# A change to a kernel

A Trainium2 kernel in raw Bass. Each change is traced through the code before it is run; then its result is given, and at the end why.

## The inputs

From the reference program:

~~~python
kernel_name = 'mk_decoder_postln_d2_seqx_r4_91c077'
~~~

The reference program's inputs, by name, type and shape:

~~~text
x: float32 [8, 256, 512]
ctx_2048: float32 [8, 256, 512]
mask_BxSxS2_ff0: float32 [8, 256, 256]
L0_attn_Wq: float32 [512, 2048]
L0_attn_Wk: float32 [512, 1024]
L0_attn_Wv: float32 [512, 1024]
L0_attn_Wg: float32 [512, 8]
L0_attn_Wc: float32 [2048, 512]
L0_attn_bc: float32 [512]
L0_ffn_w_router: float32 [512, 128]
L0_ffn_w_gate: float32 [512, 2048]
L0_ffn_w_up: float32 [512, 2048]
L0_ffn_w_down: float32 [256, 512]
L0_ffn_amplitudes: float32 [128, 8, 2]
L0_ffn_expert_scale: float32 [128]
L0_ffn_shared_w_gate: float32 [512, 512]
L0_ffn_shared_w_up: float32 [512, 512]
L0_ffn_shared_w_down: float32 [512, 512]
L1_attn_Wq: float32 [512, 512]
L1_attn_Wk: float32 [128, 512]
L1_attn_Wv: float32 [128, 512]
L1_attn_memory: float32 [128, 128]
L1_attn_memory_norm: float32 [128, 1]
L1_attn_memory_weight: float32 [1]
L1_xattn_wq: float32 [512, 512]
L1_xattn_bq: float32 [512]
L1_xattn_wk: float32 [512, 512]
L1_xattn_bk: float32 [512]
L1_xattn_wv: float32 [512, 512]
L1_xattn_bv: float32 [512]
L1_xattn_wo: float32 [512, 512]
L1_xattn_bo: float32 [512]
L1_ffn_router_w: float32 [8, 512]
L1_ffn_down_w: float32 [8, 16, 512]
L1_ffn_up_w: float32 [8, 512, 16]
~~~

## The kernel

This version passes the check below. Parts that the changes do not touch are left out, as marked.

~~~python
from contextlib import ExitStack
import numpy as np
import concourse.bass as bass
from concourse import mybir
F32 = mybir.dt.float32
F32R = mybir.dt.float32r
BF16 = mybir.dt.bfloat16
I32 = mybir.dt.int32
ALU = mybir.AluOpType
ACTF = mybir.ActivationFunctionType
AX = mybir.AxisListType
NT = 16
# ... lines 13 to 18 left out
        self.sem, self.base, self.by = sem, base, by
# ... lines 20 to 47 left out
class Kit:
# ... lines 49 to 65 left out
    def flag(self, name, n, by=1):
        f = Flag(self.sem(name), self.told.get(name, 0), by)
# ... lines 68 to 113 left out
        self.K, self.tiles, self.by_act, self.after = K, list(tiles), by_act, after
# ... lines 115 to 233 left out
    before = [0] + [NT + 8 * k for k in range(6)]
# ... lines 235 to 1073 left out
def experts0(K, apart):
# ... lines 1075 to 1108 left out
        base, q = 80 * (p // 2), p % 2
# ... lines 1110 to 1148 left out
    def banks():
        for tick in range(first, last):
# ... lines 1151 to 1153 left out
            if tick < 159:
                for v in out_at.get(tick, ()):
                    R.use(("e_out", v), 1, o_add.upto(v + 1), among=among)
            for v in flip_at.get(tick, ()):
                R.use(("e_flip", v), 1, u_lo.upto(v + 1), among=among)
            if tick >= 159:
                for v in out_at.get(tick, ()):
# ... lines 1161 to 1174 left out
    def tensor(e):
# ... lines 1176 to 1264 left out
        for tick in range(first, last):
# ... lines 1266 to 1270 left out
            if tick < 159:
                for v in out_at.get(tick, ()):
                    out(v)
            for v in flip_at.get(tick, ()):
                flip(v)
            if tick >= 159:
                for v in out_at.get(tick, ()):
# ... lines 1278 to 1289 left out
    def scalar(e):
        for tick in range(first, last):
# ... lines 1292 to 1319 left out
            for v in flip_at.get(tick, ()):
# ... lines 1321 to 1354 left out
    def vector(e):
# ... lines 1356 to 1404 left out
        def add_out(tick):
            for v in out_at.get(tick, ()):
# ... lines 1407 to 1411 left out
        for tick in range(first, last):
# ... lines 1413 to 1423 left out
            for v in flip_at.get(tick, ()):
# ... lines 1425 to 1489 left out
                last_.then_inc(w_lo.sem, 1)
            if tick in down_at:
                k, c = down_at[tick], (2, 4, 0)[down_at[tick]]
                e.wait_ge(*d_hi.upto(k + 1))
                for a in (0, 1):
                    last_ = e.tensor_tensor(DL[:, c + a, :], dst[:, a, :], DH[:, c + a, :].bitcast(F32), ALU.subtract)
                last_.then_inc(d_lo.sem, 1)
            yield
    def sync(e):
        def fetch(w):
            k = w % 10
            if k < 2:
                for a, name in enumerate(("sgate", "sup")):
                    e.dma_start(sg[:, :, 256 * a:256 * a + 256], d[name][:, :, 256 * k:256 * k + 256]).then_inc(in_w.sem, 16)
            else:
                e.dma_start(sg[:, :, :], d["gu"][k - 2]).then_inc(in_w.sem, 16)
        def down(k):
            c = (2, 4, 0)[k]
            e.dma_start(dst[:, :, :], d["wd"][:, c:c + 2, :]).then_inc(in_d.sem, 16)
        for tick in range(first, last):
            if tick == first:
                for x in second_half:
                    e.wait_ge(*x)
                e.dma_start(dst[:, :, :].rearrange("p a c -> p (a c)")[:, 0:512].rearrange("p (k c) -> p k c", k=KC),
                            d["wr"]).then_inc(in_r.sem, 16)
                fetch(0)
            if tick == -4:
                e.wait_ge(*r_hi.upto(1))
                e.wait_ge(*r_lo.upto(1))
                down(0)
                e.wait_ge(*w_lo.upto(1))
                fetch(1)
            if tick == -2:
                for x in old:
                    e.wait_ge(*x)
                e.dma_start(am[:, :, :], d["amp"]).then_inc(in_am.sem, 16)
                e.dma_start(es[:, :], d["es"].rearrange("(n a) -> n a", a=1)).then_inc(in_am.sem, 16)
            if tick in down_at and down_at[tick] < 2:
                e.wait_ge(*d_lo.upto(down_at[tick] + 1))
                down(down_at[tick] + 1)
            if tick >= 0 and tick in split_at and split_at[tick] < 19:
                e.wait_ge(*w_lo.upto(split_at[tick] + 1))
                fetch(split_at[tick] + 1)
            yield
    K.late, K.loadable, K.past_tiles, K.last_split = norms[2:], K.cross_ends, last, max(split_at) + 1
    K.early = (*K.cross_ends, w_lo.upto(20), d_lo.upto(3), r_mm.upto(4), t_mm.upto(152))
    K.ends = (o_mm.upto(48), u_hi.upto(48), o_add.upto(48), t_add.upto(112), w_lo.upto(20), d_lo.upto(3), t_mul.upto(U), *K.cross_ends)
    return Stage(last - first, banks, tensor, scalar, vector, gpsimd, sync)
def attention1(K):
    nc, d, PS, xN, idF = K.nc, K.d, K.PS, K.xN, K.idF
    J, B = 16, 8
    ends, came, late, loadable, early = K.ends, list(K.tx), K.late, K.loadable, K.early
    W = Places(K, 0)
    WH, WL = W("aWH", [128, KC, 768], F32R), W("aWL", [128, KC, 768], F32R)
    wst = K.nc.alloc_sbuf_tensor_at("awst", [128, KC, 768], F32, offset=W.at)
    XH, XL = [], []
    for i in range(2):
        XH.append(W(f"aXH{i}", [128, KC, 256], F32R))
        XL.append(W(f"aXL{i}", [128, KC, 256], F32R))
    QH = [W(f"aQH{i}", [128, 2, 256], F32R) for i in range(2)]
    QL = [W(f"aQL{i}", [128, 2, 256], F32R) for i in range(2)]
    KH, KL, vT = W("aKH", [128, 256], F32R), W("aKL", [128, 256], F32R), W("avT", [128, 256])
    qr = [W(f"aqr{i}", [128, 2, 256]) for i in range(2)]
    e1, sgm = [W("ae0", [128, 2, 256])], [W("sgm0", [128, 2, 256])]
    qs, ks = [W("aqs0", [128, 4, 2, 256], F32R)], [W("aks0", [128, 4, 256], F32R)]
    V = [W("aV0", [128, 2, 8, 32])]
    mw, w1, w0 = W("amw", [128, 1]), W("aw1", [128, 1]), W("aw0", [128, 1])
    mem = W("mem", [128, 130])
    M = [W(f"aM{i}", [128, 2, 16]) for i in range(2)]
    rc, rm = W("arc", [128, 2, 16, 1]), W("arm", [128, 2, 2, 1])
    assert W.at <= K.floor + 44160 + 32768
    qs += [W(f"aqs{i}", [128, 4, 2, 256], F32R) for i in (1, 2, 3)]
    e1.append(W("ae1", [128, 2, 256]))
    sgm.append(W("sgm1", [128, 2, 256]))
    PT = W("aPT", [128, 8, 2, 512])
    ks += [W(f"aks{i}", [128, 4, 256], F32R) for i in (1, 2)]
    V += [W(f"aV{i}", [128, 2, 8, 32]) for i in (1, 2)]
    nT = W("anT", [128, 2, 512])
    mh, ml = W("amh", [16, 256], F32R), W("aml", [16, 256], F32R)
    oN, am = W("aoN", [128, 2, 2, 8, 16]), W("aam", [128, 2, 2, 128])
# ... lines 1570 to 1581 stand in the diff
        put(base - 4, 4, "rows", j)
        for g in (0, 1):
            put(base + 4 * g + 5, 3, "pv", j, g)
        for lag, what in ((11, "fin"), (14, "n1"), (15, "n2"), (16, "n3"), (17, "n4")):
            put(base + lag, 7, what, j)
    put(-27, 7, "gate", 0)
    for i in range(10):
        put(8 * J - 28 + 2 * i, 8, "next_load", 0, i)
    for i in (0, 1):
        put(8 * J - 14 + 4 * i, 8, "next_split", 0, i)
    for p in (0, 1):
        for i in range(4):
            if p:
                put(10 + i, 7, "late_tile", p, i)
            put(5 + 12 * p + i, 7, "late_apply", p, i)
        put(3 + 12 * p, 7, "late_stats", p)
        put(4 + 12 * p, 7, "late_root", p)
    for n in range(11):
        put(-34 + n // 2, 5, "split", 0, n)
    first, alone, last = min(at), -17, max(at) + 1
    plan = [(slot, [what for _, _, what in sorted(at.get(slot, ()), key=lambda x: x[:2])]) for slot in range(first, last)]
    in_w, in_mem, in_mw = K.dma("dma_w"), K.dma("dma_mem", 3), K.dma("dma_mem_weight")
    in_k = [K.dma("dma_stack_k%d" % y, 6 * (3 - y // 2)) for y in range(3)]
    in_q = [K.dma("dma_stack_q%d" % z, 24) for z in range(4)]
    r_in = K.dma("dma_rows_in", 4 * J)
    w_hi, w_lo = K.flag("act_w_hi", 11), K.flag("pool_w_lo", 11)
    g_exp, g_out = K.flag("act_gate", 1), K.flag("dve_gates", 3)
    cleared, ones = K.flag("pool_cleared", 6), K.flag("pool_ones", 3)
    x_mm, x_hi, x_lo = K.flag("pe_turned", B), K.flag("act_x_hi", B), K.flag("dve_x_lo", B)
    k_mm, k_hi, k_lo = K.flag("pe_keys", B), K.flag("act_k_hi", B), K.flag("dve_k_lo", B)
    u_mm, v_in = K.flag("pe_project", B), K.flag("dve_values", B)
    v_mm, v_out = K.flag("pe_values", B), K.flag("act_values", B)
    q_mm, q_raw, q_hi, q_lo = (K.flag("pe_qk", 2 * J), K.flag("act_q", 2 * J), K.flag("act_q_hi", 2 * J),
                               K.flag("pool_q_lo", J))
    l_min, l_max, l_exp, l_out = K.flag("pool_min", J), K.flag("pool_max", J), K.flag("act_elu", J), K.flag("pool_elu", J)
    e_mm, e_out = K.flag("pe_memory", J), K.flag("dve_memory", J)
    s_mm, s_max = K.flag("pe_scores", 8 * J), K.flag("dve_max", 8 * J)
    m_mm, m_hi, m_lo = K.flag("pe_max_turned", J), K.flag("act_max_hi", J), K.flag("dve_max_lo", J)
    t_mm, t_exp = K.flag("pe_scores_turned", 8 * J), K.flag("act_exp", 8 * J)
    p_mm, p_out = K.flag("pe_attended", 2 * J), K.flag("act_attended", 2 * J)
    f_mm, f_out = K.flag("pe_fin", J), K.flag("dve_quotient", J)
    added = K.flag("pool_added", 4 * J)
    blocks = [(4, 0), (4, 1), (5, None)] + [(m, h) for m in range(4) for h in (0, 1)]
    nth, of_tile, n_added = {}, {}, 0
    R, rooms = K.rooms, K.rooms.of
    norms = {}
    for what, j, i in (step for _, slot in plan for step in slot):
        bt = j // 2
        if what in ("fin", "memory"):
            for q in (0, 1):
                n_added += 1
                nth[what, j, q] = n_added, of_tile.get(2 * bt + q)
                of_tile[2 * bt + q] = n_added
                K.tx[2 * bt + q] = (added.upto(n_added),)
        elif what == "n1" and j % 2 and j < 15:
            norms[j] = Norm(K, (j - 1, j), False)
    norms[15] = Norm(K, (14, 15), True)
    def banks():
        for _, slot in plan:
            for what, j, i in slot:
                bt = j // 2
                if what == "turn_hi":
                    R.take(("a_turn", bt), 2)
                elif what == "turn_lo":
                    R.give(("a_turn", bt), 2, x_lo.upto(bt + 1))
                elif what == "key":
                    R.use(("a_key", bt), 1, k_lo.upto(bt + 1))
                elif what == "value":
                    R.use(("a_value", bt), 1, v_in.upto(bt + 1))
                elif what == "query":
                    R.use(("a_query", j, i), 1, q_hi.upto(2 * j + i + 1))
                elif what == "value_turn":
                    R.use(("a_value_turn", bt), 1, v_out.upto(bt + 1))
                elif what == "scores":
                    R.use(("a_s", j, i), 2, s_max.upto(8 * j + i + 1))
                elif what == "rows":
                    R.use(("a_m", j), 1, m_lo.upto(j + 1), pack=True)
                elif what == "turned":
                    R.use(("a_t", j, i), 2, t_exp.upto(8 * j + i + 1))
                elif what == "pv":
                    R.use(("a_pv", j, i), 1, p_out.upto(2 * j + i + 1), pack=True)
                elif what in ("fin", "memory"):
# ... lines 1664 to 1673 left out
    def tensor(e):
# ... lines 1675 to 1680 left out
        for at_slot, slot in plan:
            if at_slot in (-28, alone):
                for w in early if at_slot == -28 else ends:
                    e.wait_ge(*w)
            for what, j, i in slot:
# ... lines 1686 to 1709 left out
                elif what == "query":
# ... lines 1711 to 1723 left out
                elif what == "memory":
# ... lines 1725 to 1791 left out
    def scalar(e):
        for w in loadable:
            e.wait_ge(*w)
        for at_slot, slot in plan:
            if at_slot in (-28, alone):
                for w in early if at_slot == -28 else ends:
                    e.wait_ge(*w)
            for what, j, i in slot:
# ... lines 1800 to 1820 left out
                elif what == "query":
# ... lines 1822 to 1866 left out
    def vector(e):
        step = K.steps(e, "dve_step")
        for at_slot, slot in plan:
            if at_slot in (-28, alone):
                for w in early if at_slot == -28 else ends:
                    e.wait_ge(*w)
            for what, j, i in slot:
# ... lines 1874 to 1881 left out
                elif what == "gate":
                    e.wait_ge(*g_exp.upto(1))
                    step(e.tensor_scalar(w1[:, :], w1[:, :], 1.0, None, ALU.add))
                    e.reciprocal(w1[:, :], w1[:, :]).then_inc(g_out.sem, 1)
                    e.wait_ge(*g_out.upto(1))
                    e.tensor_scalar(w0[:, :], w1[:, :], -1.0, 1.0, ALU.mult, ALU.add).then_inc(g_out.sem, 1)
                    e.wait_ge(*in_mem.upto(3))
                    e.tensor_scalar(mem[:, 0:128], mem[:, 0:128], w1[:, 0:1], None, ALU.mult).then_inc(g_out.sem, 1)
                elif what == "late_tile":
                    late[j].early(e, step, i, i + 1)
                elif what == "late_stats":
                    late[j].stats(e, step, 4)
                    late[j].seed(e, step)
                elif what == "late_root":
                    late[j].newton(e, step)
                    late[j].hand_over(e)
                elif what == "key":
                    b = rooms["a_key", bt][0]
                    if bt:
                        e.wait_ge(*in_k[(bt - 1) % 3].upto(6 * ((bt - 1) // 3 + 1)))
                    e.wait_ge(*k_hi.upto(bt + 1))
                    e.tensor_tensor(KL[:, :], PS[:, b, 0:256], KH[:, :].bitcast(F32), ALU.subtract).then_inc(k_lo.sem, 1)
                elif what == "value":
                    if bt:
                        e.wait_ge(*v_mm.upto(bt))
                    e.wait_ge(*u_mm.upto(bt + 1))
                    e.tensor_copy(vT[:, :], PS[:, rooms["a_value", bt][0], 0:256]).then_inc(v_in.sem, 1)
                elif what == "memory":
                    b = rooms["a_memory", j][0]
                    if j:
                        e.wait_ge(*added.upto(nth["memory", j - 1, 1][0]))
                    e.wait_ge(*e_mm.upto(j + 1))
                    v = PS[:, b:b + 2, :].rearrange("p q (a c) -> p q a c", a=2)
                    step(e.reciprocal(rm[:, :, :, :], v[:, :, :, 128:129]))
                    e.tensor_tensor(am[:, :, :, :], v[:, :, :, 0:128], rm[:, :, :, :].broadcast_to([128, 2, 2, 128]),
                                    ALU.mult).then_inc(e_out.sem, 1)
                elif what == "scores":
                    b = rooms["a_s", j, i][0]
                    if j >= 2 and i == 0:
                        e.wait_ge(*m_mm.upto(j - 1))
                    e.wait_ge(*s_mm.upto(8 * j + i + 1))
                    e.tensor_reduce(M[j % 2][:, :, :].rearrange("x q (h c) -> x h q c", h=2)[:, :, :, i],
                                    PS[:, b:b + 2, :].rearrange("p h (q k) -> p h q k", q=2), AX.X,
                                    ALU.max).then_inc(s_max.sem, 1)
                elif what == "rows":
                    b = rooms["a_m", j][0]
                    e.wait_ge(*m_hi.upto(j + 1))
                    if j:
                        e.wait_ge(*r_in.upto(4 * j))
                    e.scalar_tensor_tensor(out=ml[:, :], in0=PS[0:16, b, 0:256], scalar=-1.0, in1=mh[:, :].bitcast(F32),
                                           op0=ALU.mult, op1=ALU.subtract).then_inc(m_lo.sem, 1)
                elif what == "fin":
                    b = rooms["a_fin", j][0]
                    if j:
                        e.wait_ge(*added.upto(nth["fin", j - 1, 1][0]))
                    e.wait_ge(*f_mm.upto(j + 1))
                    v = PS[:, b:b + 2, :].rearrange("p q (h c) -> p q h c", c=32)
                    step(e.reciprocal(rc[:, :, :, :], v[:, :, :, 16:17]))
                    e.tensor_tensor(oN[:, :, :, :, :].rearrange("p q a h c -> p q (a h) c"), v[:, :, :, 0:16],
                                    rc[:, :, :, :].broadcast_to([128, 2, 16, 16]), ALU.mult).then_inc(f_out.sem, 1)
                elif j in norms and j < 15:
                    if what == "n1":
                        norms[j].stats(e, step)
                    elif what == "n2":
                        norms[j].seed(e, step)
                    elif what == "n3":
                        norms[j].newton(e, step)
                    elif what == "n4":
                        norms[j].apply_dve(e)
            yield
    def gpsimd(e):
        for w in loadable:
            e.wait_ge(*w)
        def clear(y):
            e.memset(ks[y][:, :, :].bitcast(F32), 1.0).then_inc(ones.sem, 1)
            e.memset(V[y][:, :, :, 16:32], 0.0).then_inc(cleared.sem, 1)
            e.wait_ge(*cleared.upto(2 * y + 1))
            e.memset(V[y][:, :, :, 16:17], 1.0).then_inc(cleared.sem, 1)
            e.wait_ge(*cleared.upto(2 * y + 2))
        for at_slot, slot in plan:
# ... lines 1962 to 1969 stand in the diff
                    m, h = blocks[i]
                    e.wait_ge(*w_hi.upto(i + 1))
                    e.tensor_tensor(part(WL, m, h), source(m, h), part(WH, m, h).bitcast(F32),
                                    ALU.subtract).then_inc(w_lo.sem, 1)
                elif what == "query" and i:
                    if j >= 2:
                        e.wait_ge(*in_q[(j - 2) % 4].upto(6 * ((j - 2) // 4 + 1)))
                    e.wait_ge(*q_raw.upto(2 * j + 2))
                    e.wait_ge(*q_hi.upto(2 * j + 2))
                    e.tensor_tensor(QL[j % 2][:, :, :], qr[j % 2][:, :, :], QH[j % 2][:, :, :].bitcast(F32),
                                    ALU.subtract).then_inc(q_lo.sem, 1)
                    e.wait_ge(*q_lo.upto(j + 1))
                    e.tensor_scalar(e1[j % 2][:, :, :], qr[j % 2][:, :, :], 0.0, None, ALU.min).then_inc(l_min.sem, 1)
                    e.wait_ge(*l_min.upto(j + 1))
                    e.tensor_scalar(qr[j % 2][:, :, :], qr[j % 2][:, :, :], 0.0, -1.0, ALU.max, ALU.add).then_inc(l_max.sem, 1)
                elif what == "next_split":
                    if i == 0:
                        for w in (*(f.upto(24) for f in in_q), *(f.upto(6 * (3 - y // 2)) for y, f in enumerate(in_k)),
                                  l_out.upto(J), l_exp.upto(J), v_mm.upto(B)):
                            e.wait_ge(*w)
                    K.next_split(e, i)
                elif what == "elu":
                    if j >= 2:
                        e.wait_ge(*e_mm.upto(j - 1))
                    e.wait_ge(*l_max.upto(j + 1))
                    e.wait_ge(*l_exp.upto(j + 1))
                    e.tensor_tensor(sgm[j % 2][:, :, :], e1[j % 2][:, :, :], qr[j % 2][:, :, :], ALU.add).then_inc(l_out.sem, 1)
                elif what in ("memory", "fin"):
                    e.wait_ge(*(e_out if what == "memory" else f_out).upto(j + 1))
                    for q in (0, 1):
                        t, before = 2 * bt + q, nth[what, j, q][1]
                        c = slice(256 * mp, 256 * mp + 256)
                        src = (am[:, q, :, :].rearrange("p a c -> p (a c)") if what == "memory" else
                               oN[:, q, :, :, :].rearrange("p a h c -> p (a h c)"))
                        for w in came[t] if before is None else (added.upto(before),):
                            e.wait_ge(*w)
                        e.tensor_tensor(xN[:, t, c], src, xN[:, t, c], ALU.add).then_inc(added.sem, 1)
            yield
    def sync(e):
        for at_slot, slot in plan:
            if at_slot == first:
                for w in loadable:
                    e.wait_ge(*w)
                e.dma_start(wst[:, :, :], d["aw"]).then_inc(in_w.sem, 16)
            elif at_slot == -28:
                for w in early:
                    e.wait_ge(*w)
                e.dma_start(mw[:, :], d["memw"].rearrange("(a n) -> a n", a=1).broadcast_to([128, 1])).then_inc(in_mw.sem, 16)
                for h in (0, 1):
                    e.dma_start(mem[64 * h:64 * h + 64, 0:128],
                                d["mem"].rearrange("(p h r) c -> h r p c", h=2, r=16)[h]).then_inc(in_mem.sem, 16)
                e.dma_start(mem[:, 128:129], d["memn"].rearrange("(p h r) c -> h r p c", h=2, r=16),
                            allow_slow_non_contiguous=True).then_inc(in_mem.sem, 16)
            for what, j, i in slot:
                bt, z, y = j // 2, j % 4, (j // 2) % 3
                if what == "key":
                    e.wait_ge(*k_hi.upto(bt + 1))
                    e.wait_ge(*k_lo.upto(bt + 1))
                    if bt < 3:
                        e.wait_ge(*ones.upto(y + 1))
                    else:
                        e.wait_ge(*t_mm.upto(8 * (2 * bt - 4)))
                    for r, s in enumerate((KH, KL, KH)):
                        for h in (0, 1):
                            e.dma_start(ks[y][64 * h + 16 * r:64 * h + 16 * r + 16, :, :].bitcast(F32),
                                        s[64 * h:64 * h + 64, :].bitcast(F32)).then_inc(in_k[y].sem, 16)
                elif what == "query" and i:
                    if j >= 4:
                        e.wait_ge(*t_mm.upto(8 * (j - 3)))
                    elif j == 1:
                        for w in ends:
                            e.wait_ge(*w)
                    e.wait_ge(*q_hi.upto(2 * j + 2))
                    for r in (0, 1, 2):
                        if r == 2:
                            e.wait_ge(*q_lo.upto(j + 1))
                        for h in (0, 1):
                            e.dma_start(qs[z][64 * h + 16 * r:64 * h + 16 * r + 16, :, :, :].bitcast(F32),
                                        (QL if r == 2 else QH)[j % 2][64 * h:64 * h + 64, :, :].bitcast(F32)
                                        ).then_inc(in_q[z].sem, 16)
# ... lines 2050 to 2068 left out
def cross1(K):
# ... lines 2070 to 2117 left out
    def put(slot, order, what, j, i=0):
        at.setdefault(slot, []).append((order, len(at), (what, j, i)))
# ... lines 2120 to 2126 left out
    for i, what in enumerate(("late1", "late2", "late3", "late4")):
        put((2, 6, 10, 12)[i], 6, what, 0)
    for j in range(J):
        base = 8 * j
# ... lines 2131 to 2165 left out
        if j % 2:
            for i, what in zip({5: (24, 24, 25, 26), 7: (16, 16, 16, 16)}.get(j, (22, 23, 26, 29)), ("n1", "n2", "n3", "n4")):
# ... lines 2168 to 2170 left out
    plan = [(slot, [what for _, _, what in sorted(at.get(slot, ()), key=lambda x: x[:2])]) for slot in range(first, last)]
# ... lines 2172 to 2202 left out
    def banks():
        R = K.self_rooms
        for at_slot, slot in plan:
            if at_slot == alone:
# ... lines 2207 to 2263 left out
    def tensor(e):
        for at_slot, slot in plan:
            if at_slot == alone:
# ... lines 2267 to 2407 left out
    def scalar(e):
        for at_slot, slot in plan:
            if at_slot == alone:
# ... lines 2411 to 2489 left out
    def vector(e):
# ... lines 2491 to 2495 left out
        for at_slot, slot in plan:
            if at_slot == alone:
# ... lines 2498 to 2648 left out
    def gpsimd(e):
        step = K.steps(e, "pool_step")
        for at_slot, slot in plan:
            if at_slot == alone:
# ... lines 2653 to 2708 left out
    def sync(e):
        for at_slot, slot in plan:
            if at_slot == alone:
# ... lines 2712 to 3183 left out
~~~

## The check

Each version is built for the chip and then run in the instruction-level simulator with its race detector on. The run must end, and the outputs must be finite and agree with the reference within bounds. A version can fail by a data race, a semaphore race, a deadlock, NaN or inf, wrong values, a read of memory that it has not written, or a refusal by the build. The simulator fills memory that was never written with NaN and refuses most reads of bytes that still belong to an earlier tile. The race detector takes semaphore waits and drains, with what follows from them, as order. Queue order serves between TensorE's matmuls and transposes, except in the row-tile case below; on another engine it does not order a compute instruction's write after an earlier compute instruction's read, whatever the distance. It also counts as data races, when nothing orders them, two engines on one PSUM bank and 32-partition quadrant, reads included; two matmuls from different row tiles of one tiling mode into one bank and quadrant; and two Pool instructions in which different Q7 cores both read or both write the same 16 partitions, the cores being counted from each operand's start partition. A wait on an engine's compute instruction covers its earlier compute instructions. Most reads of SBUF or PSUM bytes last written under another tensor's name are refused, padding included.

## Change 1, to the kernel above

~~~diff
--- before.py
+++ after.py
@@ -1570,12 +1570,13 @@
     at = {}
     def put(slot, order, what, j, i=0):
         at.setdefault(slot, []).append((order, len(at), (what, j, i)))
+    behind_rows = {("memory", 0, 0): 6, ("memory", 1, 0): 9, ("query", 2, 1): 3}
     for j in range(J):
         base = 8 * j
         for lead, what, i in (((28, "turn_hi", 0), (27, "turn_lo", 0), (26, "key", 0), (25, "value", 0), (24, "query", 0),
                                (23, "value_turn", 0), (22, "query", 1), (20, "elu", 0), (11, "memory", 0)) if j % 2 == 0 else
                               ((28, "query", 0), (26, "query", 1), (24, "elu", 0), (18, "memory", 0))):
-            put(base - lead, 6, what, j, i)
+            put(base - lead + behind_rows.get((what, j, i), 0), 6, what, j, i)
         for u in range(8):
             put(base - 13 + u, 0, "scores", j, u)
             put(base + u, 1, "turned", j, u)
@@ -1962,8 +1963,8 @@
             if at_slot in (-28, alone):
                 for w in early if at_slot == -28 else ends:
                     e.wait_ge(*w)
-                for y in (0,) if at_slot == -28 else (1, 2):
-                    clear(y)
+            for y in {-28: (0,), -12: (1, 2)}.get(at_slot, ()):
+                clear(y)
             for what, j, i in slot:
                 bt, mp = j // 2, j % 2
                 if what == "split":
~~~

### Trace

1. The diff, in order.
 - Hunk 1a adds the dict `behind_rows`: extra slots for ("memory",0,0) +6, ("memory",1,0) +9 and ("query",2,1) +3.
 - Hunk 1b adds that extra to `put(base - lead ...)`. It moves every engine's part of those steps, hence q_mm, q_raw, q_hi, q_lo, l_min, l_max, e_mm, e_out and added, and the PSUM rooms of a_query and a_memory.
 - Hunk 2 moves the Pool `clear(1)`, `clear(2)` (ks[1], ks[2], V[1], V[2], flags ones and cleared) from slot -17 to slot -12. `clear(0)` stays at -28.

2. New slots by hand, base = 8*j.
 - memory 0: 0-11 = -11, now -5. memory 1: 8-18 = -10, now -1. memory 2 stays at 16-11 = 5.
 - query (2,1): 16-22 = -6, now -3.
 - Unmoved neighbours: query (2,0) at -8, elu 2 at 16-20 = -4, query (3,0) at 24-28 = -4, query (3,1) at -2, elu 3 at 0.

3. Hunk 2: does any reader of the cleared tiles come too early, or does the move drop the `ends` wait? On Pool, `ends` is still waited for at `alone` = -17, ahead of -12. The memset of ks[1] increments `ones` to 2, and sync's key step for bt = 1 (slot 16-26 = -10) has `e.wait_ge(*ones.upto(y + 1))` with y = 1. bt = 2 (slot 6) waits for 3. Inside clear, the 1.0 memset waits for the 0.0 memset through `cleared`. The scalar writer of V for value_turn is left out; its bt = 1 step sits at -7, after -12. No Pool step between -17 and -12 in the printed code needs these clears.

4. Memory moves: do the counts still run in order? memory 0 (-5), memory 1 (-1), memory 2 (5): e_mm, e_out and `added` keep their sequence, and nth is computed by walking plan, so it follows the move. Pool's elu 2 waits for e_mm >= 1: memory 0 at -5 precedes -4. elu 3 at 0 waits for e_mm >= 2: memory 1 at -1 precedes it. Memory 0 needs l_out 1, from elu 0 at -20; memory 1 needs elu 1 at 8-24 = -16. These two shifts are consistent among the printed lines.

5. Query (2,1): does anything that consumes it stay in front? Pool at "query" with i = 1 ends in `...ALU.max, ALU.add).then_inc(l_max.sem, 1)`. It runs once per j: query (0,1) at -22 gives 1, query (1,1) at 8-26 = -18 gives 2, query (2,1) now at -3 gives 3, and query (3,1) at -2 gives 4.
Pool at "elu" has `e.wait_ge(*l_max.upto(j + 1))`. For j = 2 that is 3 above the flag's base, at slot -4.
Before the change the increment sat at -6 and the wait at -4. Now the wait is at -4 and the increment at -3, both in the same Pool generator. The Pool queue is strict FIFO per the Trainium skill's PSUM page, so its wait is never passed.

6. Can another engine supply the third l_max? l_max is `K.flag("pool_max", J)`, with one printed increment, on Pool, one per j. query (3,1) on Pool comes at -2, also behind the stuck wait. So l_max stays at 2 for ever, and elu 2 never runs.

7. Second consequence of the same shift: query (3,0) at -4 now goes ahead of query (2,1) at -3, while waits are numbered 2*j+i+1. Sync at (2,1) waits for q_hi >= 6, which a scalar write for (3,0) could meet, so its DMA of QH[0] might race with the write of the i = 1 half. Does that come first? Slot -4 holds elu 2 ahead of query (3,0): same order 6, and j = 2 is put earlier. Scalar's elu reads e1, which Pool writes in its query (2,1) step under l_min. Its wait is in a left-out line; if it waits for l_min 3, scalar halts there with q_hi at 5, and sync's wait for 6 never passes. The race is therefore only possible, depending on an unseen line.

8. Weighing: the clears and memory moves close in the printed lines. The Pool queue waiting at elu 2 for its own later l_max increment holds on every schedule, and needs no unseen line. The out-of-order query count is a lesser, conditional fault. The forecast is a hang with Pool stopped at l_max = 3.

Verdict before the run: it deadlocks (chance of passing: 2 in 100).

### Result

The version deadlocked.

~~~text
DeadlockException: Deadlock detected!
simulate(): machine quiescent with 15 timeline(s) still parked — deadlock:
  Core 0: PL waits for an instruction of its own.
  Core 0: PL is stuck at I-27796 (EventSemaphore, just before kernel.py:1997): pool_max (Sem214) is 2 and must be >= 3. PL I-27805 (TensorScalarPtr, kernel.py:1985) would add 1, but comes 5 instructions after this wait, on the same engine; 13 more instructions would add to it.
  Core 0: SP is stuck at I-28932 (DMACopy, kernel.py:2048): act_q_hi (Sem126) is 101 and must be >= 102. ACT I-18743 (Activation, kernel.py:1829) would add 1, but comes 3 instructions after I-18738, where ACT is stuck; 26 more instructions would add to it.
  Core 0: DVE is stuck at I-24337 (TensorReduce, kernel.py:1924): pe_scores (Sem138) is 76 and must be >= 77. PE I-10310 (Matmult, kernel.py:1746) would add 1, but comes 3 instructio
~~~

## Trying a fix

Steps 5 and 6 hold: PL waits at line 1997 for `pool_max` 3; line 1985's increment comes later on PL. The message is cut in the DVE line. Query (2,1) must precede elu 2 and query (3,0); slot -4 does that, still behind `rows` 0, moving only the faulty entry.

~~~diff
--- before.py
+++ after.py
@@ -1571,5 +1571,5 @@
     def put(slot, order, what, j, i=0):
         at.setdefault(slot, []).append((order, len(at), (what, j, i)))
-    behind_rows = {("memory", 0, 0): 6, ("memory", 1, 0): 9, ("query", 2, 1): 3}
+    behind_rows = {("memory", 0, 0): 6, ("memory", 1, 0): 9, ("query", 2, 1): 2}
     for j in range(J):
         base = 8 * j
~~~

Slot -4 now runs `rows` 0 (order 4), then query (2,1), elu 2 and query (3,0), all of order 6 in the order they were put. The third `l_max` increment precedes its wait, and the `2 * j + i + 1` counts ascend again. The memory and clear moves stay. The main risk is a race or wait in the left-out scalar and tensor lines, or a PSUM room taken in the new order, which the deadlock hid. Chance of passing: 77 in 100.

The patched version passed the check.

The run confirms that putting query (2,1) ahead of elu 2 in slot -4 ends the hang and keeps the checked results right; the patched version was not run on a chip. The patch cures the fault. It gives up one of the three slots by which that step was moved, and keeps the memory and clear moves.

## Why change 1 failed

The rule comes from the code and the message: an engine cannot pass its own wait, so an increment that only a later instruction of the same engine makes can never release it. The Trainium skill's PSUM page also calls the GpSimdE queue strict FIFO. Before the change the query step at -6 stood two slots ahead of elu 2. A chip would hang as well (not run).

The trace in hindsight. The forecast was right, and by the true cause. Steps 5 and 6 decided it, and both hold.

Step 7 rested on left-out scalar lines for what elu reads and waits on. The message agrees with its "q_hi at 5": 101 against 102 is one short of the sixth count. SP stands at that wait, so the possible race on `QH[0]` was not reached in this run. In the patched version query (2,1) again precedes query (3,0), both in slot -4, so the counts follow the order of the steps.

The passing result settles the doubts of steps 3 and 4 for the patched version as a whole: with the moved clears and memory steps in it, it passes the check.

To carry over. When a step is moved to a later slot of a shared plan, list for each engine the increments it carries, and check that no wait that only those increments can meet stands ahead of them in the same engine's program, the order within one slot included.
